# A change to a kernel

A Trainium2 kernel in Tile for eight cores. Each change is traced through the code before it is run; then its result is given, and at the end why.

## The inputs

From the reference program:

~~~python
kernel_name = 'mk_macaron_d1_jaxref_r8_0d8d45'
~~~

The reference program's inputs, by name, type and shape, before any split over the cores:

~~~text
L0_attn_x: bfloat16 [2, 1024, 128]
L0_attn_Wq: bfloat16 [128, 128]
L0_attn_Wk: bfloat16 [128, 128]
L0_attn_Wv: bfloat16 [128, 128]
L0_ffn_Wqkv: bfloat16 [6, 128, 3072]
L0_ffn_q_scale: bfloat16 [6, 64]
L0_ffn_k_scale: bfloat16 [6, 64]
L0_ffn_Wo: bfloat16 [6, 1024, 128]
L0_ffn_ln_g: bfloat16 [6, 128]
L0_ffn_ln_b: bfloat16 [6, 128]
L0_ffn_W1: bfloat16 [6, 128, 682]
L0_ffn_b1: bfloat16 [6, 682]
L0_ffn_W2: bfloat16 [6, 341, 128]
L0_ffn_b2: bfloat16 [6, 128]
~~~

## The kernel

This version passes the check below.

~~~python
import contextlib
import numpy as np
from concourse import bass, mybir
from concourse.kernels.custom_comms.mesh import tile_mesh_allgather_device
BF = mybir.dt.bfloat16
F32 = mybir.dt.float32
I32 = mybir.dt.int32
ACT = mybir.ActivationFunctionType
ALU = mybir.AluOpType
NOSYNC = mybir.DependencyInfo(mybir.DependencyClass.NoSync, mybir.DependencyReason.DATA)
NL = 6
C = 128
HX = 36
XW = HX + 2 * C
HK = 32
NH = 16
DI = 341
NEG = -30000.0
GROUPS = [list(range(8))]
A, B = 0, 1
def input_shard_spec():
    return {}
def _host_tables():
    half = np.arange(0, 64, 2, dtype=np.float64)
    inv_freq = 1.0 / 10000.0 ** (half / 64)
    base = (half + 0.4 * 64) / (1.4 * 64)
    t = np.arange(HK + 2 * C, dtype=np.float64)
    ang = inv_freq[:, None] * t[None, :]
    zeta = base[:, None] ** ((t[None, :] - 144.0) / 16.0)
    c, s = np.cos(ang), np.sin(ang)
    tabs = [c * zeta, s * zeta, c / zeta, s / zeta]
    return np.concatenate([np.tile(a, (4, 1))[:, None, :] for a in tabs], axis=1)
def _host_masks():
    j = np.arange(C)[:, None]
    a = np.arange(C)[None, :]
    own = np.where((a - j >= 0) & (a - j <= 32), 0.0, NEG)
    a32 = np.arange(32)[None, :]
    blk = np.where(a32 <= np.arange(32)[:, None], 0.0, NEG)
    mb = np.full((C, 160), NEG)
    mb[:, :C] = own
    mb[96:, C:] = blk
    ma = np.full((4, C, 4, 160), NEG)
    ma[:, :, :, :C] = own[None, :, None, :]
    for first in range(1, 4):
        for g in range(4):
            ma[first, 32 * g : 32 * g + 32, g, C:] = blk
    return mb, ma
def kernel(tc, ins, outs):
    nc = tc.nc
    out = outs[0]
    PS = bass.MemoryType.PSUM
    x_flat = ins["L0_attn_x"][:, :, :].rearrange("b n d -> (b n) d")
    def inline(name, arr, dt=F32):
        return nc.inline_tensor(np.ascontiguousarray(arr.astype(mybir.dt.np(dt))), name=name)
    n2_np = np.zeros((128, 4, 128))
    rb_np = np.zeros((128, 4, 128))
    for g in range(4):
        for h in range(4):
            n2_np[32 * h : 32 * h + 32, g, 32 * g + 8 * h : 32 * g + 8 * h + 8] = 1.0
            rb_np[32 * g + 8 * h, g, 32 * h : 32 * h + 32] = 1.0
    sel_np = np.zeros((128, NL, 162))
    for l in range(NL):
        sel_np[l, l, :] = 1.0
        sel_np[32 + l, l, :] = 1.0
    cparts = [np.concatenate([np.eye(128), np.full((128, 128), 1.0 / 128)], axis=1), np.eye(128) - 1.0 / 128, n2_np.reshape(128, 512), rb_np.reshape(128, 512), sel_np.reshape(128, NL * 162)]
    cpack_np = np.concatenate(cparts, axis=1)
    offs = np.cumsum([0] + [p.shape[1] for p in cparts])
    mask_b, mask_a = _host_masks()
    cpack_d = inline("cpack", cpack_np, BF)
    tabs_d = inline("rot_tabs", _host_tables())
    maskb_d = inline("mask_b", np.repeat(mask_b[:, None, :], 2, axis=1), BF)
    maska_d = inline("mask_a", mask_a, BF)
    flag_d = inline("flag_tab", np.repeat(np.array([0.0, 1.0, 1.0, 1.0])[:, None, None], 128, axis=1))
    pid = nc.partition_id()
    vpid = nc.vector.partition_id()
    mm = nc.tensor.matmul
    tt = nc.vector.tensor_tensor
    ts = nc.vector.tensor_scalar
    with contextlib.ExitStack() as st:
        const = st.enter_context(tc.tile_pool(name="const", bufs=1))
        wpool = st.enter_context(tc.tile_pool(name="weights", bufs=1))
        stg = st.enter_context(tc.tile_pool(name="stage", bufs=1))
        res = st.enter_context(tc.tile_pool(name="res", bufs=2))
        wk = st.enter_context(tc.tile_pool(name="work", bufs=1))
        wk2 = st.enter_context(tc.tile_pool(name="work2", bufs=2))
        wkg = st.enter_context(tc.tile_pool(name="workg", bufs=4))
        wkr = st.enter_context(tc.tile_pool(name="workr", bufs=8))
        wkq = st.enter_context(tc.tile_pool(name="workq", bufs=10))
        ps_a = st.enter_context(tc.tile_pool(name="ps_a", bufs=2, space=PS))
        ps_s = st.enter_context(tc.tile_pool(name="ps_s", bufs=1, space=PS))
        sbank = [ps_s.tile([128, 3, 160], F32, name=f"sb{h}") for h in range(4)]
        def keep_warm(prev, bank):
            i = mm(sbank[bank][:, :, :], lhsT=ident, rhs=cpack[:, 0:480], start=True, stop=True)
            after(i, prev)
            after(i, state["bank"][bank])
            state["bank"][bank] = i
            return i
        def psum(shape, name, dt=F32, tag="a"):
            return ps_a.tile(shape, dt, name=name, tag=tag)
        state = {"exp_after": None, "exp_insts": [], "slot": 0, "bank": [None] * 4}
        def after(inst, prev):
            if prev is not None:
                tc.add_manual_dep(inst.ins, prev.ins.name, NOSYNC, reason="activation table order")
        def act_exp(*a, **k):
            i = nc.scalar.activation(*a, **k)
            after(i, state["exp_after"])
            state["exp_insts"].append(i)
            return i
        state["exp_after"] = nc.scalar.preload_act_table_set("natural_log_exp_and_others")
        x_tok = const.tile([128, 3, 128], BF, name="x_tok")
        halo_start = ((pid + 7) % 8) * 256 + (256 - HX)
        nc.sync.dma_start(out=x_tok[:, 0:2, :], in_=x_flat[bass.ds(pid * 256, 256), :].rearrange("(a p) d -> p a d", p=128))
        nc.sync.dma_start(out=x_tok[0:HX, 2, :], in_=x_flat[bass.ds(halo_start, HX), :])
        cpack = const.tile([128, cpack_np.shape[1]], BF, name="cpack_b")
        nc.scalar.dma_start(out=cpack[:], in_=cpack_d[:, :])
        ident = cpack[:, 0:128]
        onesm = cpack[:, 128:256]
        cmat = cpack[:, offs[1] : offs[2]]
        n2sel = cpack[:, offs[2] : offs[3]].rearrange("p (g c) -> p g c", g=4)
        rbsel = cpack[:, offs[3] : offs[4]].rearrange("p (g c) -> p g c", g=4)
        sel = cpack[:, offs[4] : offs[5]].rearrange("p (l c) -> p l c", l=NL)
        flag = const.tile([128, 1], F32, name="flag")
        nc.scalar.dma_start(out=flag[:], in_=flag_d[bass.ds(pid % 4, 1), :, :].rearrange("o p s -> (o p) s"))
        wqk, wv, wo, w1, w2, raw = [], [], [], [], [], [None] * NL
        for l in range(NL):
            wqk.append(wpool.tile([128, 2, 4, 2, 128], BF, name=f"wqk{l}"))
            wv.append(wpool.tile([128, 1024], BF, name=f"wv{l}"))
            wo.append(wpool.tile([128, 8, 128], BF, name=f"wo{l}"))
            w1.append(wpool.tile([128, 2, 384], BF, name=f"w1_{l}"))
            w2.append(wpool.tile([128, 3, 128], BF, name=f"w2_{l}"))
        def load_weights(l):
            raw[l] = stg.tile([128, 2048], BF, name="wqk_raw")
            nc.sync.dma_start(out=raw[l][:], in_=ins["L0_ffn_Wqkv"][l, :, 0:2048])
            nc.sync.dma_start(out=wv[l][:], in_=ins["L0_ffn_Wqkv"][l, :, 2048:3072])
            nc.sync.dma_start(out=wo[l][:], in_=ins["L0_ffn_Wo"][l, :, :].rearrange("(c p) d -> p c d", p=128))
            nc.gpsimd.memset(w1[l][:, :, DI:384], 0.0)
            nc.sync.dma_start(out=w1[l][:, :, 0:DI], in_=ins["L0_ffn_W1"][l, :, :].rearrange("p (a f) -> p a f", a=2))
            nc.gpsimd.memset(w2[l][64:128, 2, :], 0.0)
            nc.sync.dma_start(out=w2[l][:, 0:2, :], in_=ins["L0_ffn_W2"][l, 0:256, :].rearrange("(c p) d -> p c d", p=128))
            nc.sync.dma_start(out=w2[l][0:85, 2, :], in_=ins["L0_ffn_W2"][l, 256:341, :])
        def prep_wqk(l, eng):
            for i in range(2):
                for g in range(4):
                    c = i * 1024 + g * 256
                    eng.tensor_copy(
                        wqk[l][:, i, g, :, :].rearrange("p s (h d) -> p s h d", h=4),
                        raw[l][:, c : c + 256].rearrange("p (h s d) -> p s h d", h=4, s=2),
                    )
        load_weights(0)
        tabs_f = wk.tile([128, 4, HK + 2 * C], F32, name="tabs_f", tag="big")
        nc.scalar.dma_start(out=tabs_f[:], in_=tabs_d[:, :, :])
        maskb = const.tile([128, 2, 160], BF, name="maskb")
        nc.scalar.dma_start(out=maskb[:], in_=maskb_d[:, :, :])
        maska = const.tile([128, 4, 160], BF, name="maska")
        nc.scalar.dma_start(out=maska[:], in_=maska_d[bass.ds(pid % 4, 1), :, :, :].rearrange("o p s q -> (o p) s q"))
        prow = const.tile([18, 128], BF, name="prow")
        qrow = const.tile([24, 128], BF, name="qrow")
        for i, nm in enumerate(["L0_ffn_b2", "L0_ffn_ln_g", "L0_ffn_ln_b"]):
            nc.gpsimd.dma_start(out=prow[6 * i : 6 * i + 6, :], in_=ins[nm][:, :])
        for i, nm in enumerate(["L0_ffn_q_scale", "L0_ffn_k_scale"]):
            for hf in range(2):
                r = (i * 2 + hf) * 6
                nc.gpsimd.dma_start(out=qrow[r : r + 6, 0:32], in_=ins[nm][:, hf * 32 : hf * 32 + 32])
        b1all = const.tile([128, 2, 384], BF, name="b1all")
        nc.gpsimd.memset(b1all[:], 0.0)
        nc.gpsimd.dma_start(out=b1all[0:NL, :, 0:DI], in_=ins["L0_ffn_b1"][:, :].rearrange("l (a f) -> l a f", a=2))
        vt = [[const.tile([128, NH, 65], BF, name=f"vt{c}{k}") for k in range(2)] for c in range(2)]
        vhs = [const.tile([128, 4, 65], BF, name=f"vh{k}") for k in range(2)]
        xzb = [const.tile([128, 640], BF, name=f"xz{k}") for k in range(2)]
        for k in range(2):
            nc.gpsimd.memset(xzb[k][:], 0.0)
        pbuf = [const.tile([128, 4, 4, 256], BF, name=f"pb{c}") for c in range(2)]
        epst = const.tile([128, 1], F32, name="epst")
        nc.vector.memset(epst[:], 1e-5)
        for c in range(2):
            for k in range(2):
                nc.gpsimd.memset(vt[c][k][:, :, 64:65], 1.0)
            nc.gpsimd.memset(vhs[c][:, :, 64:65], 1.0)
            nc.gpsimd.memset(pbuf[c][:, :, :, 160:256], 0.0)
        lnk = const.tile([128, 1], F32, name="lnk")
        nc.vector.memset(lnk[:], float(10.0 * np.log(2.0)))
        blnsel = const.tile([128, NL, 128], BF, name="blnsel")
        nc.gpsimd.memset(blnsel[:], 0.0)
        rs_all = const.tile([128, 2 * NL * 2, NH], F32, name="rs_all")
        for rep in range(1, 4):
            nc.vector.tensor_copy(qrow[:, rep * 32 : rep * 32 + 32], qrow[:, 0:32])
        pp = psum([128, 128], "pt", BF)
        nc.tensor.transpose(pp[:, 0:18], prow[:, :], ident[0:18, 0:18])
        nc.tensor.transpose(pp[:, 64:88], qrow[:, :], ident[0:24, 0:24])
        pcol = const.tile([128, 128], F32, name="pcol")
        nc.vector.tensor_copy(pcol[:, 0:18], pp[:, 0:18])
        nc.vector.tensor_copy(pcol[:, 64:88], pp[:, 64:88])
        for l in range(NL):
            nc.vector.tensor_copy(blnsel[:, l, 32 + l : 33 + l], pcol[:, 12 + l : 13 + l])
        nqs = const.tile([128, 24], F32, name="nqs")
        ts(nqs[:], pcol[:, 64:88], -1.0, None, op0=ALU.mult)
        def prep_bias(l):
            for part in range(2):
                pb = psum([128, 384], "pb")
                mm(pb[:], lhsT=blnsel[:, l, :], rhs=w1[l][:, part, :], start=True, stop=True)
                tt(b1all[32:64, part, :], b1all[32:64, part, :], pb[32:64, :], op=ALU.add)
        tabs = [None] * NL
        def prep_tab(l, eng):
            tb = const.tile([128, 2, 2, 2, HK + 2 * C], BF, name=f"tab{l}")
            for i in range(2):
                qa = pcol[:, 64 + (2 * i) * 6 + l : 65 + (2 * i) * 6 + l]
                qb = pcol[:, 64 + (2 * i + 1) * 6 + l : 65 + (2 * i + 1) * 6 + l]
                nqb = nqs[:, (2 * i + 1) * 6 + l : (2 * i + 1) * 6 + l + 1]
                cs, sn = tabs_f[:, 2 * i, :], tabs_f[:, 2 * i + 1, :]
                eng.tensor_scalar(tb[:, 0, i, 0, :], cs, qa, None, op0=ALU.mult)
                eng.tensor_scalar(tb[:, 0, i, 1, :], cs, qb, None, op0=ALU.mult)
                eng.tensor_scalar(tb[:, 1, i, 0, :], sn, qa, None, op0=ALU.mult)
                eng.tensor_scalar(tb[:, 1, i, 1, :], sn, nqb, None, op0=ALU.mult)
            tabs[l] = tb
        def layer_norm(src, n):
            xc = psum([128, n], "xc")
            i = mm(xc[:], lhsT=cmat, rhs=src, start=True, stop=True)
            keep_warm(i, 0)
            keep_warm(i, 1)
            sq = wk.tile([128, XW], BF, name="lnsq")
            nc.scalar.activation(sq[:, 0:n], xc[:], ACT.Square)
            var = psum([128, n], "var")
            i = mm(var[:], lhsT=onesm, rhs=sq[:, 0:n], start=True, stop=True)
            keep_warm(i, 2)
            keep_warm(i, 3)
            keep_warm(i, 0)
            y = wk.tile([128, XW], F32, name="rstd")
            act_exp(y[:, 0:n], var[:], ACT.Ln, bias=epst[:, 0:1])
            act_exp(y[:, 0:n], y[:, 0:n], ACT.Exp, scale=-0.5)
            return xc, y
        def shift_cols(x, c0, n, name):
            xs = wk2.tile([128, n], BF, name=name)
            nc.gpsimd.tensor_copy(xs[0:64, :], x[0:64, c0 : c0 + n])
            nc.vector.tensor_copy(xs[64:128, :], x[64:128, c0 - 1 : c0 + n - 1])
            return xs
        def project(c, l, par, xs):
            o = HK if c == A else 0
            own = xs[:, o : o + C]
            t0 = HK + c * C
            tb = tabs[l]
            n2 = psum([128, 2, C], "n2")
            pr = []
            for g in range(4):
                pt = psum([128, 2, 2, C], "proj", tag="p")
                for i in range(2):
                    for s in range(2):
                        mm(pt[:, i, s, :], lhsT=wqk[l][:, i, g, s, :], rhs=own, start=True, stop=True)
                qk = wkg.tile([128, 2, 2, C], BF, name="qk")
                nc.scalar.copy(qk[:], pt[:])
                sq = wk2.tile([128, 2, 2, C], BF, name="sq")
                tt(sq[:], qk[:], qk[:], op=ALU.mult)
                for s in range(2):
                    i = mm(n2[:], lhsT=n2sel[:, g, :], rhs=sq[:, :, s, :], start=(g == 0 and s == 0), stop=(g == 3 and s == 1))
                keep_warm(i, g)
                p = wk2.tile([128, 2, 4, C], BF, name="rot")
                qkm = qk[:].rearrange("p i s t -> p (i s) t")
                tt(
                    p[:],
                    qkm.unsqueeze(1).broadcast_to([128, 2, 4, C]),
                    tb[:, :, :, :, t0 : t0 + C].rearrange("p j i s t -> p j (i s) t"),
                    op=ALU.mult,
                )
                pa = wkr.tile([128, 2, 2, C], BF, name="rota")
                p1 = p[:, 0, :, :].rearrange("p (i s) t -> p i s t", i=2)
                p2 = p[:, 1, :, :].rearrange("p (i s) t -> p i s t", i=2)
                nc.gpsimd.tensor_tensor(pa[:], p1, p2[:, :, ::-1, :], op=ALU.add)
                pr.append(pa)
            lnt = wk.tile([128, 2 * C + HK], F32, name=f"lnt{c}")
            ts(lnt[:, 0 : 2 * C], n2[:].rearrange("p i t -> p (i t)"), 1e-24, None, op0=ALU.max)
            pah = None
            if c == A:
                ph = psum([128, 4, 2, HK], "projh", tag="p")
                for g in range(4):
                    for s in range(2):
                        mm(ph[:, g, s, :], lhsT=wqk[l][:, 1, g, s, :], rhs=xs[:, 0:HK], start=True, stop=True)
                kh = wk.tile([128, 4, 2, HK], BF, name="kh")
                nc.scalar.copy(kh[:], ph[:])
                sqh = wk.tile([128, 4, 2, HK], BF, name="sqh")
                tt(sqh[:], kh[:], kh[:], op=ALU.mult)
                n2h = psum([128, HK], "n2h")
                for g in range(4):
                    for s in range(2):
                        mm(n2h[:], lhsT=n2sel[:, g, :], rhs=sqh[:, g, s, :], start=(g == 0 and s == 0), stop=(g == 3 and s == 1))
                ts(lnt[:, 2 * C : 2 * C + HK], n2h[:], 1e-24, None, op0=ALU.max)
                pph = [wk.tile([128, 4, 2, HK], BF, name=f"roth{j}") for j in range(2)]
                for j in range(2):
                    tt(pph[j][:], kh[:], tb[:, j, 1, :, 0:HK].unsqueeze(1).broadcast_to([128, 4, 2, HK]), op=ALU.mult)
                pah = wk.tile([128, 4, 2, HK], BF, name="rotha")
                tt(pah[:], pph[0][:], pph[1][:, :, ::-1, :], op=ALU.add)
                xz = xzb[par]
                nc.gpsimd.tensor_copy(xz[:].rearrange("p (g c) -> p g c", c=160)[:, :, 0:HK], xs[:, 0:HK].unsqueeze(1).broadcast_to([128, 4, HK]))
                pv = psum([128, 4, 64], "vhps", tag="p")
                for g in range(4):
                    mm(pv[:], lhsT=xz[:, g * C : g * C + C], rhs=wv[l][:, g * 256 : g * 256 + 256], start=(g == 0), stop=(g == 3))
                nc.scalar.copy(vhs[par][:, :, 0:64], pv[:])
            for hf in range(2):
                pv = psum([128, 8, 64], "vps", tag="p")
                mm(pv[:], lhsT=own, rhs=wv[l][:, hf * 512 : hf * 512 + 512], start=True, stop=True)
                nc.scalar.copy(vt[c][par][:, hf * 8 : hf * 8 + 8, 0:64], pv[:])
            return pr, pah, lnt
        def normalize(c, pr, pah, lnt):
            w = 2 * C + (HK if c == A else 0)
            rb = wk.tile([128, 2 * C + HK], BF, name=f"rb{c}")
            act_exp(lnt[:, 0:w], lnt[:, 0:w], ACT.Ln, scale=float(2.0**20))
            act_exp(rb[:, 0:w], lnt[:, 0:w], ACT.Exp, scale=-0.5, bias=lnk[:, 0:1])
            qf = []
            for g in range(4):
                rp = psum([128, 2, C], "rp")
                mm(rp[:], lhsT=rbsel[:, g, :], rhs=rb[:, 0 : 2 * C], start=True, stop=True)
                rps = wkg.tile([128, 2, C], BF, name="rps")
                nc.scalar.copy(rps[:], rp[:])
                f = wkq.tile([128, 2, 2, C], BF, name="qf")
                tt(f[:], pr[g][:], rps[:].unsqueeze(2).broadcast_to([128, 2, 2, C]), op=ALU.mult)
                qf.append(f)
            kfh = None
            if c == A:
                rph = psum([128, 4, HK], "rph")
                for g in range(4):
                    mm(rph[:, g, :], lhsT=rbsel[:, g, :], rhs=rb[:, 2 * C : w], start=True, stop=True)
                kfh = wk2.tile([128, 2, 4, HK], BF, name="kfh")
                tt(kfh[:], pah[:].rearrange("p g s t -> p s g t"), rph[:].unsqueeze(1).broadcast_to([128, 2, 4, HK]), op=ALU.mult)
            return qf, kfh
        def attend(c, l, par, idx, qf, kfh, qfa):
            pb = pbuf[c]
            aT = []
            def scores(g):
                z = state["slot"] % 3
                state["slot"] += 1
                msk = maska[:, g, :] if c == A else maskb[:, 0, :]
                for h in range(4):
                    i = mm(sbank[h][:, z, :], lhsT=ident, rhs=msk, start=True, stop=False)
                    after(i, state["bank"][h])
                first = True
                for s in range(2):
                    for h in range(4):
                        r = slice(32 * h, 32 * h + 32)
                        lw = kfh[r, s, :, :].rearrange("p g t -> p (g t)") if c == A else qfa[g][r, 1, s, :]
                        k = mm(
                            sbank[h][:, z, C:160],
                            lhsT=lw,
                            rhs=qf[g][r, 0, s, 0:32],
                            start=False,
                            stop=False,
                            tile_position=(32 * h, 0),
                        )
                        after(k, i)
                for s in range(2):
                    for h in range(4):
                        r = slice(32 * h, 32 * h + 32)
                        state["bank"][h] = mm(
                            sbank[h][:, z, 0:C],
                            lhsT=qf[g][r, 1, s, :],
                            rhs=qf[g][r, 0, s, :],
                            start=False,
                            stop=(s == 1),
                            tile_position=(32 * h, 0),
                        )
                        after(state["bank"][h], k)
                for h in range(4):
                    act_exp(pb[:, h, g, 0:160], sbank[h][:, z, :], ACT.Exp, scale=8.0)
            def values(g):
                o = psum([128, 4, 65], "o")
                for h in range(4):
                    pvv = vhs[par][:, h, :] if c == A else vt[A][par][:, 4 * g + h, :]
                    mm(o[:, h, :], lhsT=pb[:, h, g, 0:C], rhs=vt[c][par][:, 4 * g + h, :], start=True, stop=False)
                    mm(o[:, h, :], lhsT=pb[:, h, g, C:256], rhs=pvv, start=False, stop=True)
                rs = rs_all[:, idx, 4 * g : 4 * g + 4]
                nc.vector.reciprocal(rs.unsqueeze(2), o[:, :, 64:65])
                on = wkg.tile([128, 4, 64], BF, name="on")
                tt(on[:], o[:, :, 0:64], rs.unsqueeze(2).broadcast_to([128, 4, 64]), op=ALU.mult)
                tp = psum([128, 2, C], "aT", BF, tag="p")
                for q in range(2):
                    nc.tensor.transpose(tp[:, q, :], on[:, 2 * q : 2 * q + 2, :].rearrange("p a d -> p (a d)"), ident)
                a = wkg.tile([128, 2, C], BF, name="aTs")
                nc.scalar.copy(a[:], tp[:])
                aT.append(a)
            for g in range(4):
                scores(g)
                if g > 0:
                    values(g - 1)
            values(3)
            yo = psum([128, C], "yo")
            for p in range(8):
                mm(yo[:], lhsT=wo[l][:, p, :], rhs=aT[p // 2][:, p % 2, :], start=(p == 0), stop=(p == 7))
            return yo
        def ffn_norm(l, x1):
            n = XW - 2
            xs = shift_cols(x1, 2, n, "xf")
            xc, y = layer_norm(xs[:], n)
            xn = wk.tile([128, n], BF, name="xn")
            nc.vector.scalar_tensor_tensor(xn[:], xc[:], pcol[:, 6 + l : 7 + l], y[:, 0:n], op0=ALU.mult, op1=ALU.mult)
            return xn
        def ffn(c, l, x1, x2, xn, gelu_after):
            a, e = (0, 162) if c == A else (162, 290)
            n = e - a
            pg = psum([128, 3, n], "pg", tag="p")
            pa = psum([128, 3, n], "pa", tag="p")
            for part, t in ((1, pg), (0, pa)):
                for j in range(3):
                    mm(t[:, j, :], lhsT=b1all[:, part, j * 128 : j * 128 + 128], rhs=sel[:, l, 0:n], start=True, stop=False)
                    mm(t[:, j, :], lhsT=w1[l][:, part, j * 128 : j * 128 + 128], rhs=xn[:, a:e], start=False, stop=True)
            gl = wk.tile([128, 3, n], BF, name=f"gl{c}")
            gi = nc.scalar.activation(gl[:], pg[:], ACT.Gelu)
            after(gi, gelu_after)
            ht = wk.tile([128, 3, n], BF, name=f"ht{c}")
            tt(ht[:], pa[:], gl[:], op=ALU.mult)
            y2 = psum([128, n], "y2")
            for j in range(3):
                i = mm(y2[:], lhsT=w2[l][:, j, :], rhs=ht[:, j, :], start=(j == 0), stop=(j == 2))
            keep_warm(i, 1 + c)
            nc.vector.scalar_tensor_tensor(x2[:, 2 + a : 2 + e], y2[:], pcol[:, l : l + 1], x1[:, 2 + a : 2 + e], op0=ALU.add, op1=ALU.add)
            if c == A:
                ts(x2[:, 2:HX], x2[:, 2:HX], flag[:, 0:1], None, op0=ALU.mult)
            return gi
        def halo_exchange(src, dst):
            ev = wk.tile([128, 8, HX], F32, name="halo_all")
            with tc.collective(replica_groups=GROUPS, shared_outs=[ev[:]], sems=1) as cc:
                inc = cc.remote_dma_broadcast_einops(ev[:], src, remote_sem=cc.sems[0], repeat="R p f -> S p R f")
                cc.wait_inc(cc.sems[0], inc, acquire=[ev[:]])
            ts(dst, ev[:, bass.ds((vpid + 7) % 8, 1), :].rearrange("p o f -> p (o f)"), flag[:, 0:1], None, op0=ALU.mult)
        def layer(l, stage, x):
            par = l % 2
            xsa = shift_cols(x, HX - HK, HK + C, "xsa")
            xsb = shift_cols(x, HX + C, C, "xsb")
            pja = project(A, l, par, xsa)
            pjb = project(B, l, par, xsb)
            qfa, kfh = normalize(A, *pja)
            qfb, _ = normalize(B, *pjb)
            idx = (stage * NL + l) * 2
            x1 = res.tile([128, XW], F32, name="x1")
            yb = attend(B, l, par, idx + 1, qfb, None, qfa)
            tt(x1[:, HX + C :], x[:, HX + C :], yb[:], op=ALU.add)
            halo_exchange(x1[:, XW - HX :], x1[:, 0:HX])
            ya = attend(A, l, par, idx, qfa, kfh, None)
            tt(x1[:, HX : HX + C], x[:, HX : HX + C], ya[:], op=ALU.add)
            xn = ffn_norm(l, x1)
            gp = nc.scalar.preload_act_table_set("gelu_and_others")
            for i in state["exp_insts"]:
                after(gp, i)
            state["exp_insts"] = []
            x2 = res.tile([128, XW], F32, name="x2")
            g1 = ffn(A, l, x1, x2, xn, gp)
            g2 = ffn(B, l, x1, x2, xn, gp)
            ep = nc.scalar.preload_act_table_set("natural_log_exp_and_others")
            after(ep, g1)
            after(ep, g2)
            state["exp_after"] = ep
            return x2
        xt = const.tile([128, HX + 2 * C], BF, name="xt")
        for j, (o, n) in enumerate([(HX, 128), (HX + 128, 128), (0, HX)]):
            tp = psum([128, 128], "tp", BF)
            nc.tensor.transpose(tp[:, 0:n], x_tok[0:n, j, :], ident[0:n, 0:n])
            nc.vector.tensor_copy(xt[:, o : o + n], tp[:, 0:n])
        x = res.tile([128, XW], F32, name="x2")
        xc, y = layer_norm(xt[:], XW)
        tt(x[:], xc[:], y[:], op=ALU.mult)
        ts(x[:, 0:HX], x[:, 0:HX], flag[:, 0:1], None, op0=ALU.mult)
        prep_wqk(0, nc.vector)
        prep_tab(0, nc.vector)
        prep_bias(0)
        for l in range(NL):
            if l + 1 < NL:
                load_weights(l + 1)
            x = layer(l, 0, x)
            if l + 1 < NL:
                prep_wqk(l + 1, nc.gpsimd)
                prep_tab(l + 1, nc.gpsimd)
                prep_bias(l + 1)
        x1f = const.tile([128, 2 * C], F32, name="x1f")
        nc.vector.scalar_tensor_tensor(x1f[:], x[:, HX:], 0.5, xt[:, HX:], op0=ALU.mult, op1=ALU.add)
        wat0 = const.tile([128, 3, 128], BF, name="wat")
        for i, nm in enumerate(["L0_attn_Wq", "L0_attn_Wk", "L0_attn_Wv"]):
            nc.gpsimd.dma_start(out=wat0[:, i, :], in_=ins[nm][:, :])
        wtp = psum([128, 3, 128], "wtp", BF)
        for i in range(3):
            nc.tensor.transpose(wtp[:, i, :], wat0[:, i, :], ident)
        wat = const.tile([128, 3, 128], BF, name="watT")
        nc.vector.tensor_copy(wat[:], wtp[:])
        xb1 = const.tile([128, 2 * C], BF, name="xb1")
        nc.vector.tensor_copy(xb1[:], x1f[:])
        mine = const.tile([128, 2 * C], BF, name="mine")
        xc, y = layer_norm(xb1[:], 2 * C)
        tt(mine[:], xc[:], y[:, 0 : 2 * C], op=ALU.mult)
        every = wk.tile([128, 8, 2 * C], BF, name="every", tag="ev")
        tile_mesh_allgather_device(tc, every[:], mine[:], "R p f -> S p R f", replica_groups=GROUPS)
        gb = [pbuf[c][:].rearrange("p h g q -> p (h g q)").rearrange("p (n q) -> p n q", n=4) for c in range(2)]
        gslot = [gb[0][:, 0, :], gb[0][:, 1, :], gb[0][:, 2, :], gb[1][:, 0, :], gb[0][:, 3, :], gb[1][:, 1, :], gb[1][:, 2, :]]
        nc.vector.tensor_copy(gslot[6].rearrange("p (r f) -> p r f", r=4), every[:, bass.ds(vpid & 4, 4), :])
        kfl = gslot[6]
        kT = gslot[0]
        for hf in range(2):
            pk = psum([128, 512], "pk")
            mm(pk[:], lhsT=wat[:, 1, :], rhs=kfl[:, hf * 512 : (hf + 1) * 512], start=True, stop=True)
            nc.scalar.copy(kT[:, hf * 512 : (hf + 1) * 512], pk[:])
        qT = const.tile([128, 2 * C], BF, name="qT")
        pq = psum([128, 2 * C], "pq")
        mm(pq[:], lhsT=wat[:, 0, :], rhs=mine[:], start=True, stop=True)
        nc.vector.tensor_copy(qT[:], pq[:])
        vg = gslot[1].rearrange("p (a b) -> p a b", a=8)
        for hf in range(2):
            pv = psum([128, 512], "pvg")
            for j in range(4):
                mm(pv[:, j * 128 : (j + 1) * 128], lhsT=kfl[:, (hf * 4 + j) * 128 : (hf * 4 + j + 1) * 128], rhs=wat[:, 2, :], start=True, stop=True)
            nc.scalar.copy(vg[:, hf * 4 : hf * 4 + 4, :].rearrange("p a b -> p (a b)"), pv[:])
        og = [None, None]
        for t in range(2):
            sl, mx = [], const.tile([128, 4], F32, name=f"mx{t}")
            for hf in range(2):
                sg = psum([128, 512], "sg")
                mm(sg[:], lhsT=qT[:, t * 128 : (t + 1) * 128], rhs=kT[:, hf * 512 : (hf + 1) * 512], start=True, stop=True)
                nc.vector.tensor_reduce(mx[:, hf : hf + 1], sg[:], axis=mybir.AxisListType.X, op=ALU.max)
                sl.append(sg)
            tt(mx[:, 2:3], mx[:, 0:1], mx[:, 1:2], op=ALU.max)
            ts(mx[:, 2:3], mx[:, 2:3], -1.0, None, op0=ALU.mult)
            pg = gslot[2 + t]
            sm = const.tile([128, 4], F32, name=f"sm{t}")
            for hf in range(2):
                act_exp(pg[:, hf * 512 : (hf + 1) * 512], sl[hf][:], ACT.Exp, bias=mx[:, 2:3], accum_out=sm[:, hf : hf + 1])
            tt(sm[:, 2:3], sm[:, 0:1], sm[:, 1:2], op=ALU.add)
            nc.vector.reciprocal(sm[:, 3:4], sm[:, 2:3])
            ts(pg, pg, sm[:, 3:4], float(1.0 / np.sqrt(128.0)), op0=ALU.mult, op1=ALU.mult)
            ptb = gslot[4 + t].rearrange("p (a b) -> p a b", a=8)
            for hf in range(2):
                tp = psum([128, 512], "tpg", BF)
                for j in range(4):
                    nc.tensor.transpose(tp[:, j * 128 : (j + 1) * 128], pg[:, (hf * 4 + j) * 128 : (hf * 4 + j + 1) * 128], ident)
                nc.vector.tensor_copy(ptb[:, hf * 4 : hf * 4 + 4, :].rearrange("p a b -> p (a b)"), tp[:])
            og[t] = psum([128, C], "og")
            for j in range(8):
                mm(og[t][:], lhsT=vg[:, j, :], rhs=ptb[:, j, :], start=(j == 0), stop=(j == 7))
        x2f = const.tile([128, 2 * C], F32, name="x2f")
        x2fb = const.tile([128, 2 * C], BF, name="x2fb")
        for t in range(2):
            tt(x2f[:, t * C : t * C + C], x1f[:, t * C : t * C + C], og[t][:], op=ALU.add)
            nc.vector.tensor_copy(x2fb[:, t * C : t * C + C], x2f[:, t * C : t * C + C])
        for c in range(2):
            nc.gpsimd.memset(pbuf[c][:, :, :, 160:256], 0.0)
        x = res.tile([128, XW], F32, name="x2")
        xc, y = layer_norm(x2fb[:], 2 * C)
        tt(x[:, HX:], xc[:], y[:, 0 : 2 * C], op=ALU.mult)
        halo_exchange(x[:, XW - HX :], x[:, 0:HX])
        for l in range(NL):
            x = layer(l, 1, x)
        fin = const.tile([128, 2 * C], BF, name="fin")
        nc.vector.scalar_tensor_tensor(fin[:], x[:, HX:], 0.5, x2f[:], op0=ALU.mult, op1=ALU.add)
        fo = psum([128, 2, 128], "fo", BF)
        for t in range(2):
            nc.tensor.transpose(fo[:, t, :], fin[:, t * 128 : (t + 1) * 128], ident)
        fot = const.tile([128, 2, 128], BF, name="fot")
        nc.vector.tensor_copy(fot[:], fo[:])
        every3 = wk.tile([128, 8, 256], BF, name="every3", tag="ev")
        tile_mesh_allgather_device(tc, every3[:], fot[:].rearrange("p a d -> p (a d)"), "R p f -> S p R f", replica_groups=GROUPS)
        ofl = out[:, :, :].rearrange("b n d -> (b n) d").rearrange("(r a p) d -> p r a d", r=8, a=2)
        e3 = every3[:].rearrange("p r (a d) -> p r a d", a=2)
        for r in range(8):
            eng = nc.sync if r % 2 == 0 else nc.scalar
            eng.dma_start(out=ofl[:, r], in_=e3[:, r])
~~~

## The check

Each version is built for the chip and then run in the instruction-level simulator with its race detector on. The run must end, and the outputs must be finite and agree with the reference within bounds. A version can fail by a data race, a semaphore race, a deadlock, NaN or inf, wrong values, a read of memory that it has not written, or a refusal by the build. The simulator fills memory that was never written with NaN and refuses most reads of bytes that still belong to an earlier tile. Tile gives a tile its slot at its first write; tiles of one tag take their slots in the order in which the code first writes them, while other ready work may be reordered; a deadlock over slots is found when the kernel is built.

## Change 1, to the kernel above

~~~diff
--- before.py
+++ after.py
@@ -36,14 +36,13 @@
     own = np.where((a - j >= 0) & (a - j <= 32), 0.0, NEG)
     a32 = np.arange(32)[None, :]
     blk = np.where(a32 <= np.arange(32)[:, None], 0.0, NEG)
-    mb = np.full((C, 160), NEG)
-    mb[:, :C] = own
-    mb[96:, C:] = blk
-    ma = np.full((4, C, 4, 160), NEG)
+    ma = np.full((5, C, 4, 160), NEG)
     ma[:, :, :, :C] = own[None, :, None, :]
-    for first in range(1, 4):
+    for first in range(1, 5):
         for g in range(4):
             ma[first, 32 * g : 32 * g + 32, g, C:] = blk
+    mb = ma[4]
+    ma = ma[:4]
     return mb, ma
 def kernel(tc, ins, outs):
     nc = tc.nc
@@ -68,7 +67,7 @@
     mask_b, mask_a = _host_masks()
     cpack_d = inline("cpack", cpack_np, BF)
     tabs_d = inline("rot_tabs", _host_tables())
-    maskb_d = inline("mask_b", np.repeat(mask_b[:, None, :], 2, axis=1), BF)
+    maskb_d = inline("mask_b", mask_b, BF)
     maska_d = inline("mask_a", mask_a, BF)
     flag_d = inline("flag_tab", np.repeat(np.array([0.0, 1.0, 1.0, 1.0])[:, None, None], 128, axis=1))
     pid = nc.partition_id()
@@ -97,7 +96,7 @@
             return i
         def psum(shape, name, dt=F32, tag="a"):
             return ps_a.tile(shape, dt, name=name, tag=tag)
-        state = {"exp_after": None, "exp_insts": [], "slot": 0, "bank": [None] * 4}
+        state = {"exp_after": None, "exp_insts": [], "slot": 0, "bank": [None] * 4, "pe": None}
         def after(inst, prev):
             if prev is not None:
                 tc.add_manual_dep(inst.ins, prev.ins.name, NOSYNC, reason="activation table order")
@@ -149,7 +148,7 @@
         load_weights(0)
         tabs_f = wk.tile([128, 4, HK + 2 * C], F32, name="tabs_f", tag="big")
         nc.scalar.dma_start(out=tabs_f[:], in_=tabs_d[:, :, :])
-        maskb = const.tile([128, 2, 160], BF, name="maskb")
+        maskb = const.tile([128, 4, 160], BF, name="maskb")
         nc.scalar.dma_start(out=maskb[:], in_=maskb_d[:, :, :])
         maska = const.tile([128, 4, 160], BF, name="maska")
         nc.scalar.dma_start(out=maska[:], in_=maska_d[bass.ds(pid % 4, 1), :, :, :].rearrange("o p s q -> (o p) s q"))
@@ -165,7 +164,7 @@
         nc.gpsimd.memset(b1all[:], 0.0)
         nc.gpsimd.dma_start(out=b1all[0:NL, :, 0:DI], in_=ins["L0_ffn_b1"][:, :].rearrange("l (a f) -> l a f", a=2))
         vt = [[const.tile([128, NH, 65], BF, name=f"vt{c}{k}") for k in range(2)] for c in range(2)]
-        vhs = [const.tile([128, 4, 65], BF, name=f"vh{k}") for k in range(2)]
+        vhs = [[const.tile([128, 4, 65], BF, name=f"vh{c}{k}") for k in range(2)] for c in range(2)]
         xzb = [const.tile([128, 640], BF, name=f"xz{k}") for k in range(2)]
         for k in range(2):
             nc.gpsimd.memset(xzb[k][:], 0.0)
@@ -175,7 +174,7 @@
         for c in range(2):
             for k in range(2):
                 nc.gpsimd.memset(vt[c][k][:, :, 64:65], 1.0)
-            nc.gpsimd.memset(vhs[c][:, :, 64:65], 1.0)
+                nc.gpsimd.memset(vhs[c][k][:, :, 64:65], 1.0)
             nc.gpsimd.memset(pbuf[c][:, :, :, 160:256], 0.0)
         lnk = const.tile([128, 1], F32, name="lnk")
         nc.vector.memset(lnk[:], float(10.0 * np.log(2.0)))
@@ -212,18 +211,20 @@
                 eng.tensor_scalar(tb[:, 1, i, 0, :], sn, qa, None, op0=ALU.mult)
                 eng.tensor_scalar(tb[:, 1, i, 1, :], sn, nqb, None, op0=ALU.mult)
             tabs[l] = tb
-        def layer_norm(src, n):
+        def layer_norm(src, n, warm=False):
             xc = psum([128, n], "xc")
             i = mm(xc[:], lhsT=cmat, rhs=src, start=True, stop=True)
-            keep_warm(i, 0)
-            keep_warm(i, 1)
+            if warm:
+                keep_warm(i, 0)
+                keep_warm(i, 1)
             sq = wk.tile([128, XW], BF, name="lnsq")
             nc.scalar.activation(sq[:, 0:n], xc[:], ACT.Square)
             var = psum([128, n], "var")
             i = mm(var[:], lhsT=onesm, rhs=sq[:, 0:n], start=True, stop=True)
-            keep_warm(i, 2)
-            keep_warm(i, 3)
-            keep_warm(i, 0)
+            if warm:
+                keep_warm(i, 2)
+                keep_warm(i, 3)
+                keep_warm(i, 0)
             y = wk.tile([128, XW], F32, name="rstd")
             act_exp(y[:, 0:n], var[:], ACT.Ln, bias=epst[:, 0:1])
             act_exp(y[:, 0:n], y[:, 0:n], ACT.Exp, scale=-0.5)
@@ -233,12 +234,12 @@
             nc.gpsimd.tensor_copy(xs[0:64, :], x[0:64, c0 : c0 + n])
             nc.vector.tensor_copy(xs[64:128, :], x[64:128, c0 - 1 : c0 + n - 1])
             return xs
-        def project(c, l, par, xs):
-            o = HK if c == A else 0
-            own = xs[:, o : o + C]
+        def project(c, l, par, xs, warm):
+            own = xs[:, HK : HK + C]
+            halo = xs[:, 0:HK]
             t0 = HK + c * C
             tb = tabs[l]
-            n2 = psum([128, 2, C], "n2")
+            n2 = psum([128, 2 * C], "n2")
             pr = []
             for g in range(4):
                 pt = psum([128, 2, 2, C], "proj", tag="p")
@@ -251,7 +252,8 @@
                 tt(sq[:], qk[:], qk[:], op=ALU.mult)
                 for s in range(2):
                     i = mm(n2[:], lhsT=n2sel[:, g, :], rhs=sq[:, :, s, :], start=(g == 0 and s == 0), stop=(g == 3 and s == 1))
-                keep_warm(i, g)
+                if warm:
+                    keep_warm(i, g)
                 p = wk2.tile([128, 2, 4, C], BF, name="rot")
                 qkm = qk[:].rearrange("p i s t -> p (i s) t")
                 tt(
@@ -265,131 +267,140 @@
                 p2 = p[:, 1, :, :].rearrange("p (i s) t -> p i s t", i=2)
                 nc.gpsimd.tensor_tensor(pa[:], p1, p2[:, :, ::-1, :], op=ALU.add)
                 pr.append(pa)
-            lnt = wk.tile([128, 2 * C + HK], F32, name=f"lnt{c}")
-            ts(lnt[:, 0 : 2 * C], n2[:].rearrange("p i t -> p (i t)"), 1e-24, None, op0=ALU.max)
-            pah = None
-            if c == A:
-                ph = psum([128, 4, 2, HK], "projh", tag="p")
-                for g in range(4):
-                    for s in range(2):
-                        mm(ph[:, g, s, :], lhsT=wqk[l][:, 1, g, s, :], rhs=xs[:, 0:HK], start=True, stop=True)
-                kh = wk.tile([128, 4, 2, HK], BF, name="kh")
-                nc.scalar.copy(kh[:], ph[:])
-                sqh = wk.tile([128, 4, 2, HK], BF, name="sqh")
-                tt(sqh[:], kh[:], kh[:], op=ALU.mult)
-                n2h = psum([128, HK], "n2h")
-                for g in range(4):
-                    for s in range(2):
-                        mm(n2h[:], lhsT=n2sel[:, g, :], rhs=sqh[:, g, s, :], start=(g == 0 and s == 0), stop=(g == 3 and s == 1))
-                ts(lnt[:, 2 * C : 2 * C + HK], n2h[:], 1e-24, None, op0=ALU.max)
-                pph = [wk.tile([128, 4, 2, HK], BF, name=f"roth{j}") for j in range(2)]
-                for j in range(2):
-                    tt(pph[j][:], kh[:], tb[:, j, 1, :, 0:HK].unsqueeze(1).broadcast_to([128, 4, 2, HK]), op=ALU.mult)
-                pah = wk.tile([128, 4, 2, HK], BF, name="rotha")
-                tt(pah[:], pph[0][:], pph[1][:, :, ::-1, :], op=ALU.add)
-                xz = xzb[par]
-                nc.gpsimd.tensor_copy(xz[:].rearrange("p (g c) -> p g c", c=160)[:, :, 0:HK], xs[:, 0:HK].unsqueeze(1).broadcast_to([128, 4, HK]))
-                pv = psum([128, 4, 64], "vhps", tag="p")
-                for g in range(4):
-                    mm(pv[:], lhsT=xz[:, g * C : g * C + C], rhs=wv[l][:, g * 256 : g * 256 + 256], start=(g == 0), stop=(g == 3))
-                nc.scalar.copy(vhs[par][:, :, 0:64], pv[:])
+            ph = psum([128, 4, 2, HK], "projh", tag="p")
+            for g in range(4):
+                for s in range(2):
+                    mm(ph[:, g, s, :], lhsT=wqk[l][:, 1, g, s, :], rhs=halo, start=True, stop=True)
+            kh = wk.tile([128, 4, 2, HK], BF, name="kh")
+            nc.scalar.copy(kh[:], ph[:])
+            sqh = wk.tile([128, 4, 2, HK], BF, name="sqh")
+            nc.gpsimd.tensor_tensor(sqh[:], kh[:], kh[:], op=ALU.mult)
+            n2h = psum([128, HK], "n2h")
+            for g in range(4):
+                for s in range(2):
+                    mm(n2h[:], lhsT=n2sel[:, g, :], rhs=sqh[:, g, s, :], start=(g == 0 and s == 0), stop=(g == 3 and s == 1))
+            pph = [wk.tile([128, 4, 2, HK], BF, name=f"roth{j}") for j in range(2)]
+            for j in range(2):
+                tt(pph[j][:], kh[:], tb[:, j, 1, :, t0 - HK : t0].unsqueeze(1).broadcast_to([128, 4, 2, HK]), op=ALU.mult)
+            pah = wk.tile([128, 4, 2, HK], BF, name=f"rotha{c}")
+            nc.gpsimd.tensor_tensor(pah[:], pph[0][:], pph[1][:, :, ::-1, :], op=ALU.add)
+            xz = xzb[c]
+            nc.gpsimd.tensor_copy(xz[:].rearrange("p (g c) -> p g c", c=160)[:, :, 0:HK], halo.unsqueeze(1).broadcast_to([128, 4, HK]))
             for hf in range(2):
                 pv = psum([128, 8, 64], "vps", tag="p")
                 mm(pv[:], lhsT=own, rhs=wv[l][:, hf * 512 : hf * 512 + 512], start=True, stop=True)
                 nc.scalar.copy(vt[c][par][:, hf * 8 : hf * 8 + 8, 0:64], pv[:])
-            return pr, pah, lnt
-        def normalize(c, pr, pah, lnt):
-            w = 2 * C + (HK if c == A else 0)
-            rb = wk.tile([128, 2 * C + HK], BF, name=f"rb{c}")
-            act_exp(lnt[:, 0:w], lnt[:, 0:w], ACT.Ln, scale=float(2.0**20))
-            act_exp(rb[:, 0:w], lnt[:, 0:w], ACT.Exp, scale=-0.5, bias=lnk[:, 0:1])
+            pv = psum([128, 4, 64], "vhps", tag="p")
+            for g in range(4):
+                mm(pv[:], lhsT=xz[:, g * C : g * C + C], rhs=wv[l][:, g * 256 : g * 256 + 256], start=(g == 0), stop=(g == 3))
+            nc.scalar.copy(vhs[c][par][:, :, 0:64], pv[:])
+            return pr, pah, n2, n2h
+        def normalize(c, pr, pah, n2, n2h, warm):
+            w = 2 * C + HK
+            lnt = wk.tile([128, w], F32, name=f"lnt{c}")
+            rb = wk.tile([128, w], BF, name=f"rb{c}")
+            act_exp(lnt[:, 0 : 2 * C], n2[:], ACT.Ln, scale=float(2.0**20))
+            act_exp(lnt[:, 2 * C : w], n2h[:], ACT.Ln, scale=float(2.0**20))
+            act_exp(rb[:], lnt[:], ACT.Exp, scale=-0.5, bias=lnk[:, 0:1])
+            ts(rb[:], rb[:], 1e12, None, op0=ALU.min)
             qf = []
+            rph = psum([128, 4, HK], "rph")
+            for g in range(4):
+                mm(rph[:, g, :], lhsT=rbsel[:, g, :], rhs=rb[:, 2 * C : w], start=True, stop=True)
+            kfh = wk2.tile([128, 2, 4, HK], BF, name="kfh")
+            tt(kfh[:], pah[:].rearrange("p g s t -> p s g t"), rph[:].unsqueeze(1).broadcast_to([128, 2, 4, HK]), op=ALU.mult)
             for g in range(4):
                 rp = psum([128, 2, C], "rp")
-                mm(rp[:], lhsT=rbsel[:, g, :], rhs=rb[:, 0 : 2 * C], start=True, stop=True)
+                i = mm(rp[:], lhsT=rbsel[:, g, :], rhs=rb[:, 0 : 2 * C], start=True, stop=True)
+                if warm:
+                    keep_warm(i, g)
                 rps = wkg.tile([128, 2, C], BF, name="rps")
                 nc.scalar.copy(rps[:], rp[:])
                 f = wkq.tile([128, 2, 2, C], BF, name="qf")
                 tt(f[:], pr[g][:], rps[:].unsqueeze(2).broadcast_to([128, 2, 2, C]), op=ALU.mult)
                 qf.append(f)
-            kfh = None
-            if c == A:
-                rph = psum([128, 4, HK], "rph")
-                for g in range(4):
-                    mm(rph[:, g, :], lhsT=rbsel[:, g, :], rhs=rb[:, 2 * C : w], start=True, stop=True)
-                kfh = wk2.tile([128, 2, 4, HK], BF, name="kfh")
-                tt(kfh[:], pah[:].rearrange("p g s t -> p s g t"), rph[:].unsqueeze(1).broadcast_to([128, 2, 4, HK]), op=ALU.mult)
             return qf, kfh
-        def attend(c, l, par, idx, qf, kfh, qfa):
+        def attend(c, l, par, idx, qf, kfh):
             pb = pbuf[c]
-            aT = []
+            msk = maska if c == A else maskb
+            outs_g = [None] * 4
+            aT = [None] * 4
+            yo = [None]
+            def chain(i):
+                after(i, state["pe"])
+                state["pe"] = i
+                return i
             def scores(g):
                 z = state["slot"] % 3
                 state["slot"] += 1
-                msk = maska[:, g, :] if c == A else maskb[:, 0, :]
                 for h in range(4):
-                    i = mm(sbank[h][:, z, :], lhsT=ident, rhs=msk, start=True, stop=False)
+                    i = chain(mm(sbank[h][:, z, :], lhsT=ident, rhs=msk[:, g, :], start=True, stop=False))
                     after(i, state["bank"][h])
-                first = True
                 for s in range(2):
                     for h in range(4):
                         r = slice(32 * h, 32 * h + 32)
-                        lw = kfh[r, s, :, :].rearrange("p g t -> p (g t)") if c == A else qfa[g][r, 1, s, :]
-                        k = mm(
-                            sbank[h][:, z, C:160],
-                            lhsT=lw,
-                            rhs=qf[g][r, 0, s, 0:32],
-                            start=False,
-                            stop=False,
-                            tile_position=(32 * h, 0),
+                        chain(
+                            mm(
+                                sbank[h][:, z, C:160],
+                                lhsT=kfh[r, s, :, :].rearrange("p g t -> p (g t)"),
+                                rhs=qf[g][r, 0, s, 0:32],
+                                start=False,
+                                stop=False,
+                                tile_position=(32 * h, 0),
+                            )
                         )
-                        after(k, i)
                 for s in range(2):
                     for h in range(4):
                         r = slice(32 * h, 32 * h + 32)
-                        state["bank"][h] = mm(
-                            sbank[h][:, z, 0:C],
-                            lhsT=qf[g][r, 1, s, :],
-                            rhs=qf[g][r, 0, s, :],
-                            start=False,
-                            stop=(s == 1),
-                            tile_position=(32 * h, 0),
+                        state["bank"][h] = chain(
+                            mm(
+                                sbank[h][:, z, 0:C],
+                                lhsT=qf[g][r, 1, s, :],
+                                rhs=qf[g][r, 0, s, :],
+                                start=False,
+                                stop=(s == 1),
+                                tile_position=(32 * h, 0),
+                            )
                         )
-                        after(state["bank"][h], k)
                 for h in range(4):
                     act_exp(pb[:, h, g, 0:160], sbank[h][:, z, :], ACT.Exp, scale=8.0)
             def values(g):
                 o = psum([128, 4, 65], "o")
                 for h in range(4):
-                    pvv = vhs[par][:, h, :] if c == A else vt[A][par][:, 4 * g + h, :]
-                    mm(o[:, h, :], lhsT=pb[:, h, g, 0:C], rhs=vt[c][par][:, 4 * g + h, :], start=True, stop=False)
-                    mm(o[:, h, :], lhsT=pb[:, h, g, C:256], rhs=pvv, start=False, stop=True)
+                    chain(mm(o[:, h, :], lhsT=pb[:, h, g, 0:C], rhs=vt[c][par][:, 4 * g + h, :], start=True, stop=False))
+                    chain(mm(o[:, h, :], lhsT=pb[:, h, g, C:256], rhs=vhs[c][par][:, h, :], start=False, stop=True))
                 rs = rs_all[:, idx, 4 * g : 4 * g + 4]
                 nc.vector.reciprocal(rs.unsqueeze(2), o[:, :, 64:65])
                 on = wkg.tile([128, 4, 64], BF, name="on")
                 tt(on[:], o[:, :, 0:64], rs.unsqueeze(2).broadcast_to([128, 4, 64]), op=ALU.mult)
+                outs_g[g] = on
+            def turn(g):
                 tp = psum([128, 2, C], "aT", BF, tag="p")
                 for q in range(2):
-                    nc.tensor.transpose(tp[:, q, :], on[:, 2 * q : 2 * q + 2, :].rearrange("p a d -> p (a d)"), ident)
+                    chain(nc.tensor.transpose(tp[:, q, :], outs_g[g][:, 2 * q : 2 * q + 2, :].rearrange("p a d -> p (a d)"), ident))
                 a = wkg.tile([128, 2, C], BF, name="aTs")
                 nc.scalar.copy(a[:], tp[:])
-                aT.append(a)
-            for g in range(4):
-                scores(g)
-                if g > 0:
-                    values(g - 1)
-            values(3)
-            yo = psum([128, C], "yo")
-            for p in range(8):
-                mm(yo[:], lhsT=wo[l][:, p, :], rhs=aT[p // 2][:, p % 2, :], start=(p == 0), stop=(p == 7))
-            return yo
-        def ffn_norm(l, x1):
-            n = XW - 2
-            xs = shift_cols(x1, 2, n, "xf")
-            xc, y = layer_norm(xs[:], n)
-            xn = wk.tile([128, n], BF, name="xn")
-            nc.vector.scalar_tensor_tensor(xn[:], xc[:], pcol[:, 6 + l : 7 + l], y[:, 0:n], op0=ALU.mult, op1=ALU.mult)
-            return xn
+                aT[g] = a
+            def mix(g):
+                if yo[0] is None:
+                    yo[0] = psum([128, C], "yo")
+                for q in range(2):
+                    p = 2 * g + q
+                    chain(mm(yo[0][:], lhsT=wo[l][:, p, :], rhs=aT[g][:, q, :], start=(p == 0), stop=(p == 7)))
+            for u in range(7):
+                if u < 4:
+                    scores(u)
+                if 0 <= u - 2 < 4:
+                    turn(u - 2)
+                if 0 <= u - 1 < 4:
+                    values(u - 1)
+                if 0 <= u - 3 < 4:
+                    mix(u - 3)
+            return yo[0]
+        def ffn_norm(l, x1, c0, n, xn, warm):
+            xs = shift_cols(x1, c0, n, f"xf{n}")
+            xc, y = layer_norm(xs[:], n, warm)
+            nc.vector.scalar_tensor_tensor(xn[:, c0 - 2 : c0 - 2 + n], xc[:], pcol[:, 6 + l : 7 + l], y[:, 0:n], op0=ALU.mult, op1=ALU.mult)
         def ffn(c, l, x1, x2, xn, gelu_after):
             a, e = (0, 162) if c == A else (162, 290)
             n = e - a
@@ -407,7 +418,6 @@
             y2 = psum([128, n], "y2")
             for j in range(3):
                 i = mm(y2[:], lhsT=w2[l][:, j, :], rhs=ht[:, j, :], start=(j == 0), stop=(j == 2))
-            keep_warm(i, 1 + c)
             nc.vector.scalar_tensor_tensor(x2[:, 2 + a : 2 + e], y2[:], pcol[:, l : l + 1], x1[:, 2 + a : 2 + e], op0=ALU.add, op1=ALU.add)
             if c == A:
                 ts(x2[:, 2:HX], x2[:, 2:HX], flag[:, 0:1], None, op0=ALU.mult)
@@ -420,20 +430,20 @@
             ts(dst, ev[:, bass.ds((vpid + 7) % 8, 1), :].rearrange("p o f -> p (o f)"), flag[:, 0:1], None, op0=ALU.mult)
         def layer(l, stage, x):
             par = l % 2
+            idx = (stage * NL + l) * 2
+            xsb = shift_cols(x, HX + C - HK, HK + C, "xsb")
             xsa = shift_cols(x, HX - HK, HK + C, "xsa")
-            xsb = shift_cols(x, HX + C, C, "xsb")
-            pja = project(A, l, par, xsa)
-            pjb = project(B, l, par, xsb)
-            qfa, kfh = normalize(A, *pja)
-            qfb, _ = normalize(B, *pjb)
-            idx = (stage * NL + l) * 2
             x1 = res.tile([128, XW], F32, name="x1")
-            yb = attend(B, l, par, idx + 1, qfb, None, qfa)
+            xn = wk.tile([128, XW - 2], BF, name="xn")
+            qfb, kfhb = normalize(B, *project(B, l, par, xsb, True), True)
+            qfa, kfha = normalize(A, *project(A, l, par, xsa, False), False)
+            yb = attend(B, l, par, idx + 1, qfb, kfhb)
             tt(x1[:, HX + C :], x[:, HX + C :], yb[:], op=ALU.add)
             halo_exchange(x1[:, XW - HX :], x1[:, 0:HX])
-            ya = attend(A, l, par, idx, qfa, kfh, None)
+            ya = attend(A, l, par, idx, qfa, kfha)
             tt(x1[:, HX : HX + C], x[:, HX : HX + C], ya[:], op=ALU.add)
-            xn = ffn_norm(l, x1)
+            ffn_norm(l, x1, HX + C + 1, C - 1, xn, False)
+            ffn_norm(l, x1, 2, XW - 1 - C, xn, True)
             gp = nc.scalar.preload_act_table_set("gelu_and_others")
             for i in state["exp_insts"]:
                 after(gp, i)
~~~

### Trace

1. Hunks in order.
- `_host_masks`: `ma` gets five planes; `mb = ma[4]`, shape (128, 4, 160).
- `maskb` becomes [128, 4, 160], loaded whole.
- `state` gains `"pe"`.
- `vhs` becomes `[c][k]`, and its ones column is set in the inner loop.
- `layer_norm`, `project` and `normalize` gain `warm`, which guards the `sbank` filler matmuls.
- `project` gives both blocks a 32-column halo. It indexes `xzb[c]`, moves `sqh` and `pah` to gpsimd, and returns the PSUM tiles `n2` and `n2h`.
- `normalize` allocates `lnt`, drops the 1e-24 maximum, and adds a minimum of 1e12 on `rb`.
- `attend` chains its PE instructions and is software-pipelined (`turn`, `mix`).
- `ffn_norm` is split into two column ranges.
- `layer` is reordered, with B projected first.

2. Does B's halo cover the right tokens? `shift_cols(x, HX + C - HK, HK + C, "xsb")` has c0 = 132 and n = 160, so it reads 132..291 on low partitions and 131..290 on high ones; XW = 292. The halo is 132..163, the last 32 columns of A. For B `t0` = 160, and `t0 - HK : t0` = 128..159 is the same 32 table positions. For A it is 0..31, as before.

3. Mask and packed halo. Keys are packed (g t), so rows 32g..32g+31 hold group g's halo. `ma[4, 32g:32g+32, g, C:] = blk` opens exactly those rows. In `xz`, the copy for g starts at 160g, which is offset 32g in window 128g..128g+127. At g=3 the neighbouring copy g=2 spans 320..351, below 384; at g=0 the copy g=1 begins at 160, above 127. No head leaks, and `vhs` rows match the mask rows.

4. Written before read? `vhs[c][k][:, :, 64:65]` is set for all four tiles, and columns 0:64 by `nc.scalar.copy(vhs[c][par]...)`. `xzb` is zeroed for both indices. `pbuf` columns 160:256 stay zero, and are cleared again after the middle stage. `rs_all` indices are unchanged.

5. Does the split `ffn_norm` cover `xn`? First call: c0 = 165, n = 127 gives `xn` 163..289. Second: c0 = 2, n = 163 gives 0..162. All 290 columns are written. The shifted reads are `x1` 164..290 and 1..163. Columns 164 up come from `yb`, 0..35 from the halo and 36..163 from `ya`. Every column has a writer.

6. PSUM slots. Tags "a" and "p" have two banks each, with four `sbank` banks: eight in all. In `project`, `n2` and `n2h` take both "a" slots, and both Ln reads precede `rph` and depend on nothing in tag "a" that comes later. In `attend`: o0, o1, o2 (after o0 is read), `yo` at u=3 (after o1 is read), o3 at u=4 (after o2 is read). `yo` keeps one slot until the add, and no further "a" tile is needed before it ends.

7. Can the PE chain close a cycle? u=0: scores 0. u=1: scores 1, values 0. u=2: scores 2, turn 0, values 1. u=3: scores 3, turn 1, values 2, mix 0. u=6: mix 3. `turn(0)` needs `on` of values 0, earlier in the chain; `mix(0)` needs the copy after turn 0. Every edge points backward in code order, so there is no cycle.

8. Written bits. The Trainium skill's PSUM page says that a first matmul clears the bits of the whole bank on its quadrants. Each `sbank[h]` group ends before the next mask matmul of that bank, because of the chain. The pairs `o[:, h, :]` complete one h at a time. `yo` is alone in its bank through u=3..6. Row tile h writes bank h only. Filler matmuls all come earlier or later than scores in code, tied by `state["bank"]`.

9. Rotating SBUF. `qf` needs 8 of 10 live, `rota` at most 8 of 8, `kfh` 2 of 2 (kfhb, kfha), `aTs` 4 of 4 per attend. The next first write waits only on finished readers.

10. Space, in bytes per partition with 32-byte padding: const 78400, weights 62976, stage 4096, res 4736, work 22304, work2 9664, workg 10240, workr 8192, workq 10240. The sum is 210848 against about 208 KiB, leaving about 2000. Any space taken inside the collectives is not printed; the printed tiles fit.

11. Operand rules. `sqh` and `pah` on gpsimd use SBUF only. Ln on ScalarE reads PSUM, which is allowed. `n2[:]` is flat 256 while its moving operand is 2×128; the existing `rp` and `pv` pair the same counts with different dims, and the counts agree at 256.

12. Activation tables: the two new Ln calls and the Exp go through `act_exp`, so they are after the exp preload and before `gp`. This holds for both blocks.

13. Is `n2h` ever zero, now that `1e-24` is gone? On cores with `pid % 4 == 0`, `flag` is 0.0, and `ts(x[:, 0:HX], x[:, 0:HX], flag[:, 0:1], ...)` makes the halo exactly zero before the first layer. So `xsa[:, 0:32]` = 0, `kh` = 0, `sqh` = 0, and all 128×32 entries of `n2h` are 0.

14. Follow the zero. `act_exp(lnt[:, 2 * C : w], n2h[:], ACT.Ln, scale=float(2.0**20))` takes ln(0), mathematically -inf; formerly the argument was about 1e-18 and gave about -41. The Exp then sees -0.5·(-inf) + lnk = +inf, and the ScalarE page of the Trainium skill gives exp(+Inf) = +Inf. So `rb` holds inf in 32 columns. It does not state Ln's special result at zero.

15. Does the infinity reach the result? `ts(rb[:], rb[:], 1e12, None, op0=ALU.min)` brings it to 1e12 before any matmul. The selector sum then gives about 1e12 with no 0·inf, `kfh` = 0·1e12 = 0, and the mask removes those keys. The final numbers would agree with the old clamp, since 1/sqrt(1e-24) = 1e12. What remains is infinities in `lnt` and `rb` themselves.

16. Weighing. Indices, masks, slots, chain, bits and space all close. The one open fault is -inf in `lnt` and +inf in `rb`, present on every schedule for cores 0 and 4 from the first A block. The clamp comes two instructions later, so final outputs would be finite if intermediates are not examined. The forecast is that non-finite values on the way are caught, with real doubt because the minimum repairs them.

Verdict before the run: it produces NaN or inf (chance of passing: 45 in 100).

### Result

The version produced NaN or inf.

~~~text
concourse.bass_interp.WorkerFailure: Worker process crashed during simulation: 1 (exit code 1), 5 (exit code 1)
Worker 1 raised bass_rust.NonfiniteError: dt.float32@n2h_536_set:[[32, 128], [1, 32]]_acted has 4096 nonfinite elements, 100%
(The other workers' errors are in this exception's `raised`, and on stderr.)
~~~

## Trying a fix

Steps 13 and 14 found this: the zero halo makes `n2h` all zero, and the 4096 nonfinite elements, 100%, are the 128×32 results of the unclamped Ln. Workers 1 and 5 are likely cores 0 and 4 counted from one. A positive bias keeps both PSUM-reading Ln calls.

~~~diff
--- before.py
+++ after.py
@@ -179,4 +179,6 @@
         lnk = const.tile([128, 1], F32, name="lnk")
         nc.vector.memset(lnk[:], float(10.0 * np.log(2.0)))
+        lneps = const.tile([128, 1], F32, name="lneps")
+        nc.vector.memset(lneps[:], 1e-18)
         blnsel = const.tile([128, NL, 128], BF, name="blnsel")
         nc.gpsimd.memset(blnsel[:], 0.0)
@@ -300,6 +302,6 @@
             lnt = wk.tile([128, w], F32, name=f"lnt{c}")
             rb = wk.tile([128, w], BF, name=f"rb{c}")
-            act_exp(lnt[:, 0 : 2 * C], n2[:], ACT.Ln, scale=float(2.0**20))
-            act_exp(lnt[:, 2 * C : w], n2h[:], ACT.Ln, scale=float(2.0**20))
+            act_exp(lnt[:, 0 : 2 * C], n2[:], ACT.Ln, scale=float(2.0**20), bias=lneps[:, 0:1])
+            act_exp(lnt[:, 2 * C : w], n2h[:], ACT.Ln, scale=float(2.0**20), bias=lneps[:, 0:1])
             act_exp(rb[:], lnt[:], ACT.Exp, scale=-0.5, bias=lnk[:, 0:1])
             ts(rb[:], rb[:], 1e12, None, op0=ALU.min)
~~~

At zero, Ln now sees 1e-18 and gives about -41.4; Exp gives about 1.02e12, finite, and the minimum stays harmless. Ordinary norms dwarf the bias. The new constant takes 32 padded bytes of the about 2000 counted as free. Indices, masks and slots closed in the trace, so a pass is likely. The early stop may still hide a later fault, in the collectives' space or the new order. Chance of passing: 85 in 100.

The patched version passed the check.

The run confirms that a positive bias on the Ln removes the nonfinite result and that nothing later was hidden; the patched version was not run on a chip. The patch cures the fault where it arises. It adds one constant tile and keeps both Ln calls reading PSUM. The bias on the `n2` call was not tested alone, so its need is not proven, and neither is the count of workers from one.

## Why change 1 failed

The rule comes from the message: the simulator refuses a nonfinite activation result when it is made, so the later `ALU.min` on `rb` cannot save it. Before the change, `ts(..., n2h[:], 1e-24, None, op0=ALU.max)` kept zero away from the logarithm.

On a chip, only the checker objects: +inf would be cut to 1e12, and `pah` is zero there. The ScalarE page of the Trainium skill gives exp(+Inf) = +Inf; the Ln at zero was not run.

The trace in hindsight. Steps 13 and 14 decided it, and they hold. Step 1 lists the dropped `1e-24` maximum under `normalize`, though it stood in `project`; the verdict does not turn on that. Step 14 took Ln at zero as -inf by mathematics only; the simulator settles that it is nonfinite there. Step 16's doubt whether intermediates are examined is also settled: the Ln result is refused before the minimum can act. Its "cores 0 and 4" follow the code and match the message if workers count from 1. With the patched version's constant, step 10's sum of 210848 becomes 210880; it leaves out whatever the collectives take, as that step says, and the build accepted it.

To carry over. When a floor before a logarithm is replaced by a cap after the exponential, check whether the logarithm's input can be exactly zero, here through a halo multiplied by a zero flag; the simulator refuses the nonfinite intermediate even though the cap would mend it.
